# A change to a kernel

A Trainium2 kernel in Tile for eight cores. Each change is traced through the code before it is run; then its result is given, and at the end why.

## The inputs

From the reference program:

~~~python
kernel_name = 'mk_adaln_d1_jaxref_r4_345ef3'
~~~

The reference program's inputs, by name, type and shape, before any split over the cores:

~~~text
L0_attn_x: bfloat16 [16, 512, 256]
L0_attn_w_qkv: bfloat16 [256, 768]
L0_attn_w_proj: bfloat16 [256, 256]
L0_attn_b_proj: bfloat16 [256]
L0_ffn_router_weight: bfloat16 [16, 256]
L0_ffn_router_bias: bfloat16 [16]
L0_ffn_w_gate: bfloat16 [16, 128, 256]
L0_ffn_w_up: bfloat16 [16, 128, 256]
L0_ffn_w_down: bfloat16 [16, 256, 128]
L0_c: bfloat16 [16, 256]
L0_wmod: bfloat16 [256, 1536]
~~~

## The kernel

This version passes the check below.

~~~python
from contextlib import ExitStack
import numpy as np
import concourse.tile as tile
from concourse import mybir
F32 = mybir.dt.float32
BF = mybir.dt.bfloat16
ALU = mybir.AluOpType
AF = mybir.ActivationFunctionType
SHARD = ("core_a", "core_b", "hbm")
GROUPS = [list(range(8))]
NB, S, D, H, E = 2, 512, 256, 16, 16
def input_shard_spec():
    return {
        "L0_attn_x": (SHARD, None, None),
        "L0_c": (SHARD, None),
        "L0_ffn_w_gate": (SHARD, None, None),
        "L0_ffn_w_up": (SHARD, None, None),
        "L0_ffn_w_down": (SHARD, None, None),
    }
def _trig():
    inv = (1.0 / np.float32(10000.0) ** (np.arange(0, 16, 2, dtype=np.float32) / np.float32(16))).astype(np.float32)
    ang = (np.arange(S, dtype=np.float32)[None, :] * inv[:, None]).astype(np.float32)
    c, s = np.cos(ang), np.sin(ang)
    return np.tile(np.concatenate([c, c, s, s], 0), (4, 1)).astype(np.float32)
def _fold():
    r = np.arange(128)
    return ((r[:, None] // 32 == r[None, :] // 32) & (r[:, None] % 16 == r[None, :] % 16)).astype(np.float32)
CHUNKS = [(0, 0), (0, 1), (1, 0), (1, 1)]
def kernel(tc, ins, outs):
    nc = tc.nc
    V, G, A, T = nc.vector, nc.gpsimd, nc.scalar, nc.tensor
    x_in, c_in = ins["L0_attn_x"], ins["L0_c"]
    out = outs[0]
    out_v = out[:, :, :].rearrange("(r b) (c t p) f -> b c t r (p f)", b=2, c=2, t=2, p=128)
    npbf = mybir.dt.np(BF)
    trig_d = nc.inline_tensor(_trig(), name="trig_tab")
    fold_d = nc.inline_tensor(_fold().astype(npbf), name="fold_tab")
    id_d = nc.inline_tensor(np.eye(128, dtype=np.float32), name="ident_tab")
    idb_d = nc.inline_tensor(np.eye(128).astype(npbf), name="identb_tab")
    with ExitStack() as ctx:
        cst = ctx.enter_context(tc.tile_pool(name="cst", bufs=1))
        wrk = ctx.enter_context(tc.tile_pool(name="wrk", bufs=2))
        ppool = ctx.enter_context(tc.tile_pool(name="ppool", bufs=12))
        mw = ctx.enter_context(tc.tile_pool(name="mw", bufs=2))
        dram = ctx.enter_context(tc.tile_pool(name="dram", bufs=1, space=tile.bass.MemoryType.DRAM))
        ps = ctx.enter_context(tc.psum_pool(name="ps", bufs=1))
        xt = [cst.tile([128, 4, D], BF, name=f"xt{b}") for b in range(NB)]
        ct = cst.tile([128, 2, 2], BF, name="ct")
        idf = cst.tile([128, 128], F32, name="idf")
        wmod = cst.tile([128, 2, 1536], BF, name="wmod")
        wqkv = cst.tile([128, 2, 768], BF, name="wqkv")
        trig = cst.tile([128, S], F32, name="trig")
        fold = cst.tile([128, 128], BF, name="fold")
        wmod_v = ins["L0_wmod"][:, :].rearrange("(k p) n -> p k n", p=128)
        wqkv_v = ins["L0_attn_w_qkv"][:, :].rearrange("(k p) n -> p k n", p=128)
        x0_v = x_in[0].rearrange("(t p) f -> p t f", p=128)
        for b in range(NB):
            A.dma_start(out=ct[:, :, b], in_=c_in[b].rearrange("(k p) -> p k", p=128))
        for t2 in range(2):
            nc.sync.dma_start(out=xt[0][:, 2 * t2:2 * t2 + 2], in_=x0_v[:, 2 * t2:2 * t2 + 2])
        A.dma_start(out=wmod[:, :, 0:512], in_=wmod_v[:, :, 0:512])
        nc.sync.dma_start(out=wqkv[:, :, 0:512], in_=wqkv_v[:, :, 0:512])
        idb = cst.tile([128, 128], BF, name="idb")
        nc.sync.dma_start(out=idb[:], in_=idb_d[:, :])
        A.dma_start(out=trig[:], in_=trig_d[:, :])
        nc.sync.dma_start(out=fold[:], in_=fold_d[:, :])
        nc.sync.dma_start(out=idf[:], in_=id_d[:, :])
        nc.sync.dma_start(out=xt[1][:], in_=x_in[1].rearrange("(t p) f -> p t f", p=128))
        nc.sync.dma_start(out=wmod[:, :, 512:1536], in_=wmod_v[:, :, 512:1536])
        nc.sync.dma_start(out=wqkv[:, :, 512:768], in_=wqkv_v[:, :, 512:768])
        wg = cst.tile([128, 2, D], BF, name="wg")
        nc.sync.dma_start(out=wg[:], in_=ins["L0_ffn_w_gate"][:, :, :].rearrange("e i h -> i e h"))
        wu = cst.tile([128, 2, D], BF, name="wu")
        nc.sync.dma_start(out=wu[:], in_=ins["L0_ffn_w_up"][:, :, :].rearrange("e i h -> i e h"))
        wd = cst.tile([128, 2, 2, 128], BF, name="wd")
        for j in range(2):
            nc.sync.dma_start(out=wd[:, j], in_=ins["L0_ffn_w_down"][j].rearrange("(k p) i -> p k i", p=128))
        wproj = cst.tile([128, 2, D], BF, name="wproj")
        nc.sync.dma_start(out=wproj[:], in_=ins["L0_attn_w_proj"][:, :].rearrange("(k p) n -> p k n", p=128))
        bproj = cst.tile([128, D], BF, name="bproj")
        nc.sync.dma_start(out=bproj[:], in_=ins["L0_attn_b_proj"][:].partition_broadcast(128))
        rw = cst.tile([16, D], BF, name="rw")
        nc.sync.dma_start(out=rw[:], in_=ins["L0_ffn_router_weight"][:, :])
        rbias = cst.tile([128, E], BF, name="rbias")
        nc.sync.dma_start(out=rbias[:], in_=ins["L0_ffn_router_bias"][:].partition_broadcast(128))
        wmine = cst.tile([128, 2, 6, 128], BF, name="wmine")
        wall = cst.tile([128, 8, 2, 6, 128], BF, name="wall")
        wall_f = wall[:].rearrange("p r j q i -> p r (j q i)")
        ev = {bc: [dram.tile([8, 128, D], BF, name=f"ev{bc[0]}{bc[1]}{t}") for t in range(2)] for bc in CHUNKS}
        cc = ctx.enter_context(tc.collective(replica_groups=GROUPS, sems=9,
                                             shared_outs=[wall_f] + [t[:] for bc in CHUNKS for t in ev[bc]]))
        wz = cst.tile([128, 512], BF, name="wz")
        V.memset(wz[:], 0.0)
        wps = ps.tile([128, 512], F32, tag="b7", name="wps")
        for i in range(20):
            T.matmul(wps[:], lhsT=wz[:, 0:128], rhs=wz[:], start=True, stop=True)
        mhalf = cst.tile([128, 4], F32, name="mhalf")
        G.memset(mhalf[:], -0.5)
        onesf = cst.tile([128, 128], F32, name="onesf")
        G.memset(onesf[:], 1.0)
        s64 = cst.tile([128, 128], BF, name="s64")
        G.memset(s64[:], 1.0 / 64)
        modT = cst.tile([128, 12, 2], F32, name="modT")
        def layernorm_stats(src4, n, nm):
            st = wrk.tile([128, n, 6], F32, tag=f"st{n}", name=f"st_{nm}")
            mv = wrk.tile([128, n, 2], F32, tag=f"mv{n}", name=f"mv_{nm}")
            rs = wrk.tile([128, n], F32, tag=f"rs{n}", name=f"rs_{nm}")
            for t in range(n):
                V.bn_stats(st[:, t], src4[:, t])
                V.bn_aggr(mv[:, t], st[:, t])
            V.tensor_scalar(rs[:], mv[:, :, 1], 1e-5, None, ALU.add)
            G.tensor_tensor(rs[:], rs[:], mhalf[:, :n], ALU.pow)
            return mv, rs
        parts = cst.tile([128, 2, 3, 2], BF, name="parts")
        def silu_parts():
            th = cst.tile([128, 4], F32, name="th")
            sc = cst.tile([128, 2, 2], F32, name="sc")
            r1 = cst.tile([128, 2, 2], F32, name="r1")
            ctf = ct[:, :, :].rearrange("p k b -> p (k b)")
            A.activation(th[:], ctf, AF.Tanh, scale=0.5)
            rot = rotated_weights()
            next(rot)
            V.tensor_scalar(th[:], th[:], 0.5, 0.5, ALU.mult, ALU.add)
            next(rot)
            V.tensor_mul(sc[:].rearrange("p k b -> p (k b)"), th[:], ctf)
            next(rot)
            V.tensor_copy(parts[:, :, 0], sc[:])
            next(rot)
            V.tensor_sub(r1[:], sc[:], parts[:, :, 0])
            next(rot)
            V.tensor_copy(parts[:, :, 1], r1[:])
            next(rot)
            V.tensor_sub(parts[:, :, 2], r1[:], parts[:, :, 1])
        def modulation(kinds):
            k0, n = kinds[0], len(kinds)
            mps = ps.tile([128, 2 * n, 3, 2], F32, tag="b4", name=f"mps{k0}")
            for i in range(2 * n):
                col = k0 * 256 + i * 128
                for k in range(2):
                    T.matmul(mps[:, i].rearrange("p a b -> p (a b)"), lhsT=wmod[:, k, col:col + 128],
                             rhs=parts[:, k].rearrange("p a b -> p (a b)"), start=k == 0, stop=k == 1)
            V.tensor_reduce(modT[:, 2 * k0:2 * k0 + 2 * n], mps[:].rearrange("p i a b -> p i b a"),
                            mybir.AxisListType.X, ALU.add)
            for i in (1, 4):
                if i in kinds:
                    V.tensor_scalar(modT[:, 2 * i:2 * i + 2], modT[:, 2 * i:2 * i + 2], 1.0, None, ALU.add)
            for i in (2, 5):
                if i in kinds:
                    g = modT[:, 2 * i:2 * i + 2]
                    mag, sgn = (wrk.tile([128, 2, 2], F32, tag=f"{n}", name=f"{n}{i}") for n in ("mag", "sgn"))
                    V.tensor_scalar(sgn[:], g, 0.0, 0.5, ALU.is_ge, ALU.subtract)
                    V.scalar_tensor_tensor(mag[:], g, -1.0, g, ALU.mult, ALU.max)
                    V.tensor_scalar(mag[:], mag[:], 0.25, 2.0, ALU.max, ALU.mult)
                    V.tensor_mul(g, mag[:], sgn[:])
        wqk = cst.tile([128, 2, 32, 32], BF, name="wqk")
        wv4 = wqkv[:, :, 0:512].rearrange("p k (h d) -> p k h d", d=16)
        hT, QT, KT, VV = [], [], [], []
        etag, enum = [0], ["b4", "b5", "b6", "b7"]
        def etile(shape, dt, name):
            etag[0] = (etag[0] + 1) % len(enum)
            return ps.tile(shape, dt, tag=enum[etag[0]], name=name)
        def rotated_weights():
            for k in range(2):
                yield V.tensor_copy(wqk[:, k, :, 0:16], wv4[:, k])
                yield V.tensor_scalar(wqk[:, k, :, 16:24], wv4[:, k, :, 8:16], -1.0, None, ALU.mult)
                yield V.tensor_copy(wqk[:, k, :, 24:32], wv4[:, k, :, 0:8])
        def normed(b, mv, rs):
            hn = wrk.tile([128, 4, D], BF, tag="hn", name=f"hn{b}", bufs=1)
            for t in range(4):
                V.tensor_scalar(hn[:, t], xt[b][:, t], mv[:, t, 0:1], rs[:, t:t + 1], ALU.subtract, ALU.mult)
            return hn
        def project_h(b, hn):
            ht = cst.tile([128, 2, S], BF, name=f"hT{b}")
            for f in range(2):
                pt = etile([128, 4, 128], BF, f"pt{b}{f}")
                for t in range(4):
                    T.transpose(pt[:, t], hn[:, t, f * 128:(f + 1) * 128], idb[:])
                dst = ht[:, f].rearrange("p (t q) -> p t q", t=4)
                if f == 0:
                    A.activation(dst, pt[:], AF.Identity, scale=modT[:, 2 + f, b:b + 1], bias=modT[:, f, b:b + 1])
                else:
                    V.tensor_scalar(dst, pt[:], modT[:, 2 + f, b:b + 1], modT[:, f, b:b + 1], ALU.mult, ALU.add)
            hT.append(ht)
            QT.append(cst.tile([128, 4, S], BF, name=f"QT{b}"))
            KT.append(cst.tile([128, 4, S], BF, name=f"KT{b}"))
        def project_qk(b, g):
            ht = hT[b]
            for qk in range(2):
                p1 = etile([128, S], F32, f"pq{b}{g}{qk}")
                hh = qk * 16 + g * 4
                for k in range(2):
                    T.matmul(p1[:], lhsT=wqk[:, k, hh:hh + 4, :].rearrange("p h d -> p (h d)"),
                             rhs=ht[:, k], start=k == 0, stop=k == 1)
                if qk == 1:
                    V.tensor_mul(KT[b][:, g], p1[:], trig[:])
                else:
                    aq = wrk.tile([128, S], BF, tag="aq", name=f"aq{b}{g}")
                    V.tensor_mul(aq[:], p1[:], trig[:])
                    p2 = etile([128, S], F32, f"pf{b}{g}")
                    T.matmul(p2[:], lhsT=fold[:], rhs=aq[:], start=True, stop=True)
                    A.copy(QT[b][:, g], p2[:])
        def project_v(b):
            ht = hT[b]
            vt = cst.tile([128, 4, H, 17], BF, name=f"V{b}")
            G.memset(vt[:, :, :, 16:17], 1.0)
            for t2 in range(2):
                p1 = etile([128, 2, D], F32, f"pv{b}{t2}")
                for t in range(2):
                    q0 = (t2 * 2 + t) * 128
                    for k in range(2):
                        T.matmul(p1[:, t], lhsT=ht[:, k, q0:q0 + 128], rhs=wqkv[:, k, 512:768],
                                 start=k == 0, stop=k == 1)
                A.copy(vt[:, t2 * 2:t2 * 2 + 2, :, 0:16], p1[:].rearrange("p t (h d) -> p t h d", d=16))
            VV.append(vt)
        gaw, gbb, bgs = [], [], []
        x1 = [cst.tile([128, 4, D], F32, name=f"x1_{b}") for b in range(NB)]
        def gates(b):
            gp = etile([128, 2, D], F32, f"gp{b}")
            for i, kind in enumerate((2, 5)):
                for f in range(2):
                    dg = wrk.tile([128, 128], F32, tag="dg", name=f"dg{b}{i}{f}")
                    V.tensor_scalar(dg[:], idf[:], modT[:, 2 * kind + f, b:b + 1], None, ALU.mult)
                    T.matmul(gp[:, i, f * 128:(f + 1) * 128], lhsT=onesf[:], rhs=dg[:], start=True, stop=True)
            g2 = cst.tile([128, 2, D], F32, name=f"gate{b}")
            A.copy(g2[:], gp[:])
            wp = cst.tile([128, 2, D], BF, name=f"wp{b}")
            for k in range(2):
                V.tensor_mul(wp[:, k], wproj[:, k], g2[:, 0])
            bg = wrk.tile([128, D], F32, tag="bg", name=f"bg{b}")
            V.tensor_mul(bg[:], bproj[:], g2[:, 0])
            bgc = cst.tile([128, D], BF, name=f"bgc{b}")
            G.tensor_copy(bgc[:], bg[:])
            G.tensor_sub(bg[64:128], bg[64:128], bgc[64:128])
            G.tensor_copy(bgc[64:128], bg[64:128])
            bgs.append(bgc)
            gaw.append(wp)
            gbb.append(g2)
        def weights():
            for j in range(2):
                for part in range(2):
                    p1 = etile([128, 3, 128], BF, f"pw{j}{part}")
                    for n in range(3):
                        q = part * 3 + n
                        src = (wg[:, j, (q % 2) * 128:(q % 2 + 1) * 128] if q < 2 else
                               wu[:, j, (q % 2) * 128:(q % 2 + 1) * 128] if q < 4 else wd[:, j, q % 2])
                        T.transpose(p1[:, n], src, idb[:])
                    V.tensor_copy(wmine[:, j, part * 3:part * 3 + 3], p1[:])
            inc = cc.remote_dma_broadcast_einops(wall_f, wmine[:].rearrange("p j q i -> p (j q i)"),
                                                 remote_sem=cc.sems[0], repeat="R p f -> S p R f")
            cc.wait_inc(cc.sems[0], inc, acquire=[wall_f])
        rwT = cst.tile([128, 2, E], F32, name="rwT")
        rbias_f = cst.tile([128, E], F32, name="rbias_f")
        gs8 = cst.tile([128, 2, 8], F32, name="gs8")
        G.memset(gs8[:], -1e30)
        def router_weights():
            p1 = etile([128, 2, E], BF, "prw")
            for f in range(2):
                T.transpose(p1[:, f], rw[:, f * 128:(f + 1) * 128], idb[0:16, 0:16])
            V.tensor_copy(rwT[:], p1[:])
            V.tensor_copy(rbias_f[:], rbias[:])
        h2b, cbc, P, where = {}, {}, {}, {}
        recs = cst.tile([128, 8, H], F32, name="recs")
        def bursts_of(c):
            if c == 0:
                return [[(0, 0, 256, 0), (1, 128, 128, 256)]]
            return [[(0, 256, 256, 0), (1, 256, 256, 256)], [(2, 256, 256, 0), (3, 384, 128, 256)]]
        for c in range(2):
            for n, bu in enumerate(bursts_of(c)):
                for kt, q0, nq, off in bu:
                    where[c, kt] = (n, q0, off)
        def scores(b, c, g):
            for n, bu in enumerate(bursts_of(c)):
                used = bu[-1][3] + bu[-1][2]
                s = pS.tile([128, 4, 512], F32, tag="s", name=f"s{b}{c}{g}{n}")
                for kt, q0, nq, off in bu:
                    for i in range(4):
                        T.matmul(s[:, i, off:off + nq], lhsT=KT[b][32 * i:32 * i + 32, g, kt * 128:(kt + 1) * 128],
                                 rhs=QT[b][32 * i:32 * i + 32, g, q0:q0 + nq], start=True, stop=True)
                p = ppool.tile([128, 4, 512], BF, tag="P", name=f"P{b}{c}{g}{n}")
                A.activation(p[:, :, :used], s[:, :, :used], AF.Exp, scale=0.25)
                for kt, q0, nq, off in bu:
                    if kt >= 2 * c:
                        d = off + kt * 128 - q0
                        G.affine_select(p[:, :, d:d + 128], p[:, :, d:d + 128], [[0, 4], [1, 128]],
                                        ALU.is_ge, 0.0, base=0, channel_multiplier=-1)
                P[b, c, g, n] = p
        def chain(b, c):
            hf = wrk.tile([128, 2, 256], F32, tag="h2f", name=f"h2f{b}{c}")
            hb = wrk.tile([128, 2, 256], BF, tag="h2b", name=f"h2b{b}{c}", bufs=4)
            sg = wrk.tile([128, 2, E], F32, tag="r_sg", name=f"r_sg{b}{c}")
            for tt in range(2):
                qt = 2 * c + tt
                mt = f"b{4 + tt}"
                pv = ps.tile([128, H, 17], F32, tag=mt, name=f"pv{b}{qt}")
                for h in range(H):
                    g, i = divmod(h, 4)
                    for kt in range(qt + 1):
                        n, q0, off = where[c, kt]
                        d = off + qt * 128 - q0
                        T.matmul(pv[:, h], lhsT=P[b, c, g, n][:, i, d:d + 128], rhs=VV[b][:, kt, h],
                                 start=kt == 0, stop=kt == qt)
                rec = recs[:, 4 * b + qt]
                V.reciprocal(rec, pv[:, :, 16])
                o = wrk.tile([128, H, 16], BF, tag="o", name=f"o{b}{qt}")
                V.tensor_mul(o[:], pv[:, :, 0:16], rec.unsqueeze(2).to_broadcast([128, H, 16]))
                ot_ps = ps.tile([128, 2, 128], BF, tag=mt, name=f"otp{b}{qt}")
                of = o[:].rearrange("p h d -> p (h d)")
                for f in range(2):
                    T.transpose(ot_ps[:, f], of[:, f * 128:(f + 1) * 128], idb[:])
                ot = wrk.tile([128, 2, 128], BF, tag="ot", name=f"ot{b}{qt}")
                A.copy(ot[:], ot_ps[:])
                pj = ps.tile([128, 1, D], F32, tag=mt, name=f"pj{b}{qt}")
                T.matmul(pj[:, 0], lhsT=idb[:], rhs=xt[b][:, qt], start=True, stop=False)
                T.matmul(pj[:, 0], lhsT=s64[:], rhs=bgs[b][:], start=False, stop=False)
                for f in range(2):
                    T.matmul(pj[:, 0], lhsT=ot[:, f], rhs=gaw[b][:, f], start=False, stop=f == 1)
                mv, rs = layernorm_stats(pj, 1, f"f{b}{qt}")
                A.copy(x1[b][:, qt], pj[:, 0])
                h2n = wrk.tile([128, D], F32, tag="h2n", name=f"h2n{b}{qt}")
                V.tensor_scalar(h2n[:], pj[:, 0], mv[:, 0, 0:1], rs[:, 0:1], ALU.subtract, ALU.mult)
                hp = ps.tile([128, 2, 128], F32, tag=mt, name=f"hp{b}{qt}")
                for f in range(2):
                    T.transpose(hp[:, f], h2n[:, f * 128:(f + 1) * 128], idf[:])
                for f in range(2):
                    A.activation(hf[:, f, tt * 128:(tt + 1) * 128], hp[:, f], AF.Identity,
                                 scale=modT[:, 8 + f, b:b + 1], bias=modT[:, 6 + f, b:b + 1])
                lp = ps.tile([128, E], F32, tag=mt, name=f"lp{b}{qt}")
                for f in range(2):
                    T.matmul(lp[:], lhsT=hf[:, f, tt * 128:(tt + 1) * 128], rhs=rwT[:, f], start=f == 0, stop=f == 1)
                A.activation(sg[:, tt], lp[:], AF.Exp, scale=-1.0)
                G.tensor_copy(hb[:, :, tt * 128:(tt + 1) * 128], hf[:, :, tt * 128:(tt + 1) * 128])
            h2b[b, c] = hb
            def small(shape, nm, dt=F32):
                return wrk.tile(shape, dt, tag=f"r_{nm}", name=f"r_{nm}{b}{c}")
            V.tensor_scalar(sg[:], sg[:], 1.0, None, ALU.add)
            V.reciprocal(sg[:], sg[:])
            ss = small([128, 8, 4], "ss")
            V.tensor_add(ss[:].rearrange("p (t g) d -> p t (g d)", t=2), sg[:],
                         rbias_f[:].unsqueeze(1).to_broadcast([128, 2, E]))
            mx, s3 = small([128, 8, 2], "mx"), small([128, 8, 3], "s3")
            V.tensor_tensor(mx[:], ss[:, :, 0:2], ss[:, :, 2:4], ALU.max)
            V.tensor_add(s3[:, :, 0:2], ss[:, :, 0:2], ss[:, :, 2:4])
            V.tensor_add(s3[:, :, 2:3], mx[:, :, 0:1], mx[:, :, 1:2])
            V.tensor_reduce(gs8[:, :, 0:4], s3[:].rearrange("p (t g) d -> p t g d", t=2), mybir.AxisListType.X, ALU.max)
            g8, t8 = small([128, 2, 8], "g8"), small([128, 2, 8], "t8")
            pen, mk = small([128, 2, 4], "pen"), small([128, 2, E], "mk")
            wr, wsum = small([128, 2, E], "wr"), small([128, 2], "ws")
            for tt in range(2):
                V.max(g8[:, tt], gs8[:, tt])
            for tt in range(2):
                V.tensor_scalar(pen[:, tt], gs8[:, tt, 0:4], g8[:, tt, 1:2], -1e9, ALU.is_lt, ALU.mult)
            V.tensor_add(mk[:].rearrange("p t (g d) -> p (t g) d", d=4), ss[:],
                         pen[:].rearrange("p t g -> p (t g)").unsqueeze(2).to_broadcast([128, 8, 4]))
            for tt in range(2):
                V.max(t8[:, tt], mk[:, tt])
            for tt in range(2):
                V.scalar_tensor_tensor(wr[:, tt], mk[:, tt], t8[:, tt, 3:4], sg[:, tt], ALU.is_ge, ALU.mult,
                                       accum_out=wsum[:, tt:tt + 1])
            V.tensor_scalar(wsum[:], wsum[:], 1e-20, None, ALU.add)
            V.reciprocal(wsum[:], wsum[:])
            wb = small([128, 2, E], "wb", BF)
            for tt in range(2):
                V.tensor_scalar(wb[:, tt], wr[:, tt], wsum[:, tt:tt + 1], 1.25, ALU.mult, ALU.mult)
            cd = dram.tile([16, 256], BF, name=f"cd{b}{c}")
            for tt in range(2):
                nc.sync.dma_start(out=cd[:, tt * 128:(tt + 1) * 128].rearrange("e p -> p e"), in_=wb[:, tt])
            cb = mw.tile([128, E, 256], BF, tag="cb", name=f"cb{b}{c}", bufs=2)
            nc.sync.dma_start(out=cb[:].rearrange("p e q -> p (e q)"),
                              in_=cd[:].rearrange("e q -> (e q)").partition_broadcast(128))
            cbc[b, c] = cb
        def moe(b, c, slots, acc_tag):
            hb, cb = h2b[b, c], cbc[b, c]
            acc = ps.tile([128, 2, D], F32, tag=acc_tag, name=f"acc{b}{c}")
            e = 0
            while e < E:
                slot = slots(e)
                n, gp, up = slot
                for q, dst in enumerate((gp, up)):
                    for j in range(n):
                        for k in range(2):
                            T.matmul(dst[:, j * 256:(j + 1) * 256], lhsT=wall[:, (e + j) // 2, (e + j) % 2, q * 2 + k],
                                     rhs=hb[:, k], start=k == 0, stop=k == 1)
                w = n * 256
                tn = mw.tile([128, 512], F32, tag="tn", name=f"tn{b}{c}{e}")
                A.activation(tn[:, :w], gp, AF.Tanh, scale=0.5)
                a1 = mw.tile([128, 512], F32, tag="a1", name=f"a1{b}{c}{e}")
                V.scalar_tensor_tensor(a1[:, :w], tn[:, :w], 1.0, gp, ALU.add, ALU.mult)
                a2 = mw.tile([128, 512], BF, tag="a2", name=f"a2{b}{c}{e}", bufs=3)
                V.tensor_mul(a2[:, :w], a1[:, :w], up)
                a3 = mw.tile([128, 512], BF, tag="a3", name=f"a3{b}{c}{e}", bufs=3)
                G.tensor_mul(a3[:, :w], a2[:, :w], cb[:, e:e + n].rearrange("p e q -> p (e q)"))
                for j in range(n):
                    for tt in range(2):
                        T.matmul(acc[:, tt], lhsT=a3[:, j * 256 + tt * 128:j * 256 + (tt + 1) * 128],
                                 rhs=wall[:, (e + j) // 2, (e + j) % 2, 4:6].rearrange("p a i -> p (a i)"),
                                 start=(e == 0 and j == 0 and tt == 0), stop=(e + j == E - 1), skip_group_check=True)
                e += n
            yt = wrk.tile([128, 2, D], F32, tag="yt", name=f"yt{b}{c}", bufs=1)
            V.tensor_mul(yt[:], acc[:], gbb[b][:, 1:2].to_broadcast([128, 2, D]))
            mo = wrk.tile([128, 2, D], BF, tag="mo", name=f"mo{b}{c}", bufs=4)
            V.tensor_add(mo[:], yt[:], x1[b][:, 2 * c:2 * c + 2])
            for tt in range(2):
                e, sem = ev[b, c][tt], cc.sems[1 + 2 * CHUNKS.index((b, c)) + tt]
                inc = cc.remote_dma_broadcast_einops(e[:], mo[:, tt], remote_sem=sem, repeat="R p f -> S R p f")
                cc.wait_inc(sem, inc, acquire=[e[:]])
                nc.sync.dma_start(out=out_v[b, c, tt], in_=e[:].rearrange("r p f -> r (p f)"))
        def one_bank(e):
            t = ps.tile([128, 512], F32, tag="b6", name=f"gu{nc.get_next_instruction_name()}")
            return 1, t[:, 0:256], t[:, 256:512]
        with tc.manual_schedule(engines={mybir.EngineType.DVE}):
            st0 = layernorm_stats(xt[0], 4, "a0")
            silu_parts()
            hn0 = normed(0, *st0)
            modulation([0, 1])
            project_h(0, hn0)
            st1 = layernorm_stats(xt[1], 4, "a1")
        psS = ExitStack()
        pS = psS.enter_context(tc.psum_pool(name="pS", bufs=1))
        for g in range(4):
            project_qk(0, g)
            scores(0, 0, g)
        project_v(0)
        modulation([2, 3, 4, 5])
        gates(0)
        weights()
        router_weights()
        enum[:] = ["b6", "b7"]
        project_h(1, normed(1, *st1))
        for g in range(4):
            project_qk(1, g)
            scores(0, 1, g)
            if g == 1:
                chain(0, 0)
        project_v(1)
        gates(1)
        for g in range(4):
            scores(1, 0, g)
        chain(0, 1)
        for g in range(4):
            scores(1, 1, g)
        chain(1, 0)
        chain(1, 1)
        psS.close()
        pW = ctx.enter_context(tc.psum_pool(name="pW", bufs=1, reuse_waits="tile"))
        turn = [0]
        def two_banks(late):
            def slots(e):
                turn[0] = (turn[0] + 1) % (3 if late else 2)
                pool, a = ((ps, 4), (pW, 0), (pW, 2))[turn[0] if late else 1 + turn[0]]
                g, u = (pool.tile([128, 512], F32, tag=f"{'b' if pool is ps else 'w'}{a + i}",
                                  name=f"gu{i}{nc.get_next_instruction_name()}") for i in range(2))
                return 2, g[:], u[:]
            return slots
        moe(0, 0, lambda e: one_bank(e) if e < 8 else two_banks(False)(e), "b7")
        moe(0, 1, two_banks(False), "b6")
        moe(1, 0, two_banks(True), "b7")
        moe(1, 1, two_banks(True), "b6")
~~~

## The check

Each version is built for the chip and then run in the instruction-level simulator with its race detector on. The run must end, and the outputs must be finite and agree with the reference within bounds. A version can fail by a data race, a semaphore race, a deadlock, NaN or inf, wrong values, a read of memory that it has not written, or a refusal by the build. The simulator fills memory that was never written with NaN and refuses most reads of bytes that still belong to an earlier tile. Tile gives a tile its slot at its first write; tiles of one tag take their slots in the order in which the code first writes them, while other ready work may be reordered; a deadlock over slots is found when the kernel is built. The race detector takes semaphore waits and drains, with what follows from them, as order. Queue order serves between TensorE's matmuls and transposes, except in the row-tile case below; on another engine it does not order a compute instruction's write after an earlier compute instruction's read, whatever the distance. It also counts as data races, when nothing orders them, two engines on one PSUM bank and 32-partition quadrant, reads included; two matmuls from different row tiles of one tiling mode into one bank and quadrant; and two Pool instructions in which different Q7 cores both read or both write the same 16 partitions, the cores being counted from each operand's start partition. A wait on an engine's compute instruction covers its earlier compute instructions. Most reads of SBUF or PSUM bytes last written under another tensor's name are refused, padding included.

## Change 1, to the kernel above

~~~diff
--- before.py
+++ after.py
@@ -31,7 +31,7 @@
     V, G, A, T = nc.vector, nc.gpsimd, nc.scalar, nc.tensor
     x_in, c_in = ins["L0_attn_x"], ins["L0_c"]
     out = outs[0]
-    out_v = out[:, :, :].rearrange("(r b) (c t p) f -> b c t r (p f)", b=2, c=2, t=2, p=128)
+    out_v = out[:, :, :].rearrange("(r b) (c t p) f -> b c t p r f", b=2, c=2, t=2, p=128)
     npbf = mybir.dt.np(BF)
     trig_d = nc.inline_tensor(_trig(), name="trig_tab")
     fold_d = nc.inline_tensor(_fold().astype(npbf), name="fold_tab")
@@ -40,16 +40,17 @@
     with ExitStack() as ctx:
         cst = ctx.enter_context(tc.tile_pool(name="cst", bufs=1))
         wrk = ctx.enter_context(tc.tile_pool(name="wrk", bufs=2))
-        ppool = ctx.enter_context(tc.tile_pool(name="ppool", bufs=12))
-        mw = ctx.enter_context(tc.tile_pool(name="mw", bufs=2))
+        ppool = ctx.enter_context(tc.tile_pool(name="ppool", bufs=1))
+        early = ExitStack()
+        erl = early.enter_context(tc.tile_pool(name="erl", bufs=1))
         dram = ctx.enter_context(tc.tile_pool(name="dram", bufs=1, space=tile.bass.MemoryType.DRAM))
         ps = ctx.enter_context(tc.psum_pool(name="ps", bufs=1))
         xt = [cst.tile([128, 4, D], BF, name=f"xt{b}") for b in range(NB)]
         ct = cst.tile([128, 2, 2], BF, name="ct")
         idf = cst.tile([128, 128], F32, name="idf")
-        wmod = cst.tile([128, 2, 1536], BF, name="wmod")
-        wqkv = cst.tile([128, 2, 768], BF, name="wqkv")
-        trig = cst.tile([128, S], F32, name="trig")
+        wmod = erl.tile([128, 2, 1536], BF, name="wmod")
+        wqkv = erl.tile([128, 2, 768], BF, name="wqkv")
+        trig = erl.tile([128, S], F32, name="trig")
         fold = cst.tile([128, 128], BF, name="fold")
         wmod_v = ins["L0_wmod"][:, :].rearrange("(k p) n -> p k n", p=128)
         wqkv_v = ins["L0_attn_w_qkv"][:, :].rearrange("(k p) n -> p k n", p=128)
@@ -68,11 +69,11 @@
         nc.sync.dma_start(out=xt[1][:], in_=x_in[1].rearrange("(t p) f -> p t f", p=128))
         nc.sync.dma_start(out=wmod[:, :, 512:1536], in_=wmod_v[:, :, 512:1536])
         nc.sync.dma_start(out=wqkv[:, :, 512:768], in_=wqkv_v[:, :, 512:768])
-        wg = cst.tile([128, 2, D], BF, name="wg")
+        wg = erl.tile([128, 2, D], BF, name="wg")
         nc.sync.dma_start(out=wg[:], in_=ins["L0_ffn_w_gate"][:, :, :].rearrange("e i h -> i e h"))
-        wu = cst.tile([128, 2, D], BF, name="wu")
+        wu = erl.tile([128, 2, D], BF, name="wu")
         nc.sync.dma_start(out=wu[:], in_=ins["L0_ffn_w_up"][:, :, :].rearrange("e i h -> i e h"))
-        wd = cst.tile([128, 2, 2, 128], BF, name="wd")
+        wd = erl.tile([128, 2, 2, 128], BF, name="wd")
         for j in range(2):
             nc.sync.dma_start(out=wd[:, j], in_=ins["L0_ffn_w_down"][j].rearrange("(k p) i -> p k i", p=128))
         wproj = cst.tile([128, 2, D], BF, name="wproj")
@@ -86,12 +87,13 @@
         wmine = cst.tile([128, 2, 6, 128], BF, name="wmine")
         wall = cst.tile([128, 8, 2, 6, 128], BF, name="wall")
         wall_f = wall[:].rearrange("p r j q i -> p r (j q i)")
-        ev = {bc: [dram.tile([8, 128, D], BF, name=f"ev{bc[0]}{bc[1]}{t}") for t in range(2)] for bc in CHUNKS}
+        ev = {(b, c): [cst.tile([128, 8, D], BF, name=f"ev{b}{c}{t}") if b == 1 else
+                       dram.tile([8, 128, D], BF, name=f"ev{b}{c}{t}") for t in range(2)] for b, c in CHUNKS}
         cc = ctx.enter_context(tc.collective(replica_groups=GROUPS, sems=9,
                                              shared_outs=[wall_f] + [t[:] for bc in CHUNKS for t in ev[bc]]))
-        wz = cst.tile([128, 512], BF, name="wz")
+        wz = erl.tile([128, 512], BF, name="wz")
         V.memset(wz[:], 0.0)
-        wps = ps.tile([128, 512], F32, tag="b7", name="wps")
+        wps = ps.tile([128, 512], F32, tag="acc", name="wps")
         for i in range(20):
             T.matmul(wps[:], lhsT=wz[:, 0:128], rhs=wz[:], start=True, stop=True)
         mhalf = cst.tile([128, 4], F32, name="mhalf")
@@ -133,7 +135,7 @@
             V.tensor_sub(parts[:, :, 2], r1[:], parts[:, :, 1])
         def modulation(kinds):
             k0, n = kinds[0], len(kinds)
-            mps = ps.tile([128, 2 * n, 3, 2], F32, tag="b4", name=f"mps{k0}")
+            mps = ps.tile([128, 2 * n, 3, 2], F32, tag="x", name=f"mps{k0}", bufs=3)
             for i in range(2 * n):
                 col = k0 * 256 + i * 128
                 for k in range(2):
@@ -152,25 +154,23 @@
                     V.scalar_tensor_tensor(mag[:], g, -1.0, g, ALU.mult, ALU.max)
                     V.tensor_scalar(mag[:], mag[:], 0.25, 2.0, ALU.max, ALU.mult)
                     V.tensor_mul(g, mag[:], sgn[:])
-        wqk = cst.tile([128, 2, 32, 32], BF, name="wqk")
+        wqk = erl.tile([128, 2, 32, 32], BF, name="wqk")
         wv4 = wqkv[:, :, 0:512].rearrange("p k (h d) -> p k h d", d=16)
         hT, QT, KT, VV = [], [], [], []
-        etag, enum = [0], ["b4", "b5", "b6", "b7"]
         def etile(shape, dt, name):
-            etag[0] = (etag[0] + 1) % len(enum)
-            return ps.tile(shape, dt, tag=enum[etag[0]], name=name)
+            return ps.tile(shape, dt, tag="x", name=name, bufs=3)
         def rotated_weights():
             for k in range(2):
                 yield V.tensor_copy(wqk[:, k, :, 0:16], wv4[:, k])
                 yield V.tensor_scalar(wqk[:, k, :, 16:24], wv4[:, k, :, 8:16], -1.0, None, ALU.mult)
                 yield V.tensor_copy(wqk[:, k, :, 24:32], wv4[:, k, :, 0:8])
         def normed(b, mv, rs):
-            hn = wrk.tile([128, 4, D], BF, tag="hn", name=f"hn{b}", bufs=1)
+            hn = erl.tile([128, 4, D], BF, tag="hn", name=f"hn{b}")
             for t in range(4):
                 V.tensor_scalar(hn[:, t], xt[b][:, t], mv[:, t, 0:1], rs[:, t:t + 1], ALU.subtract, ALU.mult)
             return hn
         def project_h(b, hn):
-            ht = cst.tile([128, 2, S], BF, name=f"hT{b}")
+            ht = erl.tile([128, 2, S], BF, name=f"hT{b}")
             for f in range(2):
                 pt = etile([128, 4, 128], BF, f"pt{b}{f}")
                 for t in range(4):
@@ -194,7 +194,7 @@
                 if qk == 1:
                     V.tensor_mul(KT[b][:, g], p1[:], trig[:])
                 else:
-                    aq = wrk.tile([128, S], BF, tag="aq", name=f"aq{b}{g}")
+                    aq = erl.tile([128, S], BF, tag="aq", name=f"aq{b}{g}", bufs=2)
                     V.tensor_mul(aq[:], p1[:], trig[:])
                     p2 = etile([128, S], F32, f"pf{b}{g}")
                     T.matmul(p2[:], lhsT=fold[:], rhs=aq[:], start=True, stop=True)
@@ -258,7 +258,7 @@
                 T.transpose(p1[:, f], rw[:, f * 128:(f + 1) * 128], idb[0:16, 0:16])
             V.tensor_copy(rwT[:], p1[:])
             V.tensor_copy(rbias_f[:], rbias[:])
-        h2b, cbc, P, where = {}, {}, {}, {}
+        h2b, cbc, cb_dma, P, where = {}, {}, {}, {}, {}
         recs = cst.tile([128, 8, H], F32, name="recs")
         def bursts_of(c):
             if c == 0:
@@ -268,32 +268,35 @@
             for n, bu in enumerate(bursts_of(c)):
                 for kt, q0, nq, off in bu:
                     where[c, kt] = (n, q0, off)
+        sturn = [0]
         def scores(b, c, g):
-            for n, bu in enumerate(bursts_of(c)):
-                used = bu[-1][3] + bu[-1][2]
-                s = pS.tile([128, 4, 512], F32, tag="s", name=f"s{b}{c}{g}{n}")
-                for kt, q0, nq, off in bu:
-                    for i in range(4):
-                        T.matmul(s[:, i, off:off + nq], lhsT=KT[b][32 * i:32 * i + 32, g, kt * 128:(kt + 1) * 128],
-                                 rhs=QT[b][32 * i:32 * i + 32, g, q0:q0 + nq], start=True, stop=True)
-                p = ppool.tile([128, 4, 512], BF, tag="P", name=f"P{b}{c}{g}{n}")
-                A.activation(p[:, :, :used], s[:, :, :used], AF.Exp, scale=0.25)
-                for kt, q0, nq, off in bu:
-                    if kt >= 2 * c:
-                        d = off + kt * 128 - q0
-                        G.affine_select(p[:, :, d:d + 128], p[:, :, d:d + 128], [[0, 4], [1, 128]],
-                                        ALU.is_ge, 0.0, base=0, channel_multiplier=-1)
-                P[b, c, g, n] = p
+            for hp in range(2):
+                for n, bu in enumerate(bursts_of(c)):
+                    used = bu[-1][3] + bu[-1][2]
+                    sturn[0] ^= 1
+                    s = pS.tile([128, 2, 512], F32, tag=f"s{sturn[0]}", name=f"s{b}{c}{g}{hp}{n}")
+                    for kt, q0, nq, off in bu:
+                        for i in range(2):
+                            r = 64 * hp + 32 * i
+                            T.matmul(s[:, i, off:off + nq], lhsT=KT[b][r:r + 32, g, kt * 128:(kt + 1) * 128],
+                                     rhs=QT[b][r:r + 32, g, q0:q0 + nq], start=True, stop=True)
+                    p = ppool.tile([128, 2, used], BF, tag=f"P{c}", name=f"P{b}{c}{g}{hp}{n}", bufs=8 if c == 0 else 16)
+                    A.activation(p[:], s[:, :, :used], AF.Exp, scale=0.25)
+                    for kt, q0, nq, off in bu:
+                        if kt >= 2 * c:
+                            d = off + kt * 128 - q0
+                            G.affine_select(p[:, :, d:d + 128], p[:, :, d:d + 128], [[0, 2], [1, 128]],
+                                            ALU.is_ge, 0.0, base=0, channel_multiplier=-1)
+                    P[b, c, 2 * g + hp, n] = p
         def chain(b, c):
             hf = wrk.tile([128, 2, 256], F32, tag="h2f", name=f"h2f{b}{c}")
             hb = wrk.tile([128, 2, 256], BF, tag="h2b", name=f"h2b{b}{c}", bufs=4)
             sg = wrk.tile([128, 2, E], F32, tag="r_sg", name=f"r_sg{b}{c}")
             for tt in range(2):
                 qt = 2 * c + tt
-                mt = f"b{4 + tt}"
-                pv = ps.tile([128, H, 17], F32, tag=mt, name=f"pv{b}{qt}")
+                pv = ps.tile([128, H, 17], F32, tag="x", bufs=3, name=f"pv{b}{qt}")
                 for h in range(H):
-                    g, i = divmod(h, 4)
+                    g, i = divmod(h, 2)
                     for kt in range(qt + 1):
                         n, q0, off = where[c, kt]
                         d = off + qt * 128 - q0
@@ -303,13 +306,13 @@
                 V.reciprocal(rec, pv[:, :, 16])
                 o = wrk.tile([128, H, 16], BF, tag="o", name=f"o{b}{qt}")
                 V.tensor_mul(o[:], pv[:, :, 0:16], rec.unsqueeze(2).to_broadcast([128, H, 16]))
-                ot_ps = ps.tile([128, 2, 128], BF, tag=mt, name=f"otp{b}{qt}")
+                ot_ps = ps.tile([128, 2, 128], BF, tag="x", bufs=3, name=f"otp{b}{qt}")
                 of = o[:].rearrange("p h d -> p (h d)")
                 for f in range(2):
                     T.transpose(ot_ps[:, f], of[:, f * 128:(f + 1) * 128], idb[:])
                 ot = wrk.tile([128, 2, 128], BF, tag="ot", name=f"ot{b}{qt}")
-                A.copy(ot[:], ot_ps[:])
-                pj = ps.tile([128, 1, D], F32, tag=mt, name=f"pj{b}{qt}")
+                V.tensor_copy(ot[:], ot_ps[:])
+                pj = ps.tile([128, 1, D], F32, tag="x", bufs=3, name=f"pj{b}{qt}")
                 T.matmul(pj[:, 0], lhsT=idb[:], rhs=xt[b][:, qt], start=True, stop=False)
                 T.matmul(pj[:, 0], lhsT=s64[:], rhs=bgs[b][:], start=False, stop=False)
                 for f in range(2):
@@ -318,13 +321,13 @@
                 A.copy(x1[b][:, qt], pj[:, 0])
                 h2n = wrk.tile([128, D], F32, tag="h2n", name=f"h2n{b}{qt}")
                 V.tensor_scalar(h2n[:], pj[:, 0], mv[:, 0, 0:1], rs[:, 0:1], ALU.subtract, ALU.mult)
-                hp = ps.tile([128, 2, 128], F32, tag=mt, name=f"hp{b}{qt}")
+                hp = ps.tile([128, 2, 128], F32, tag="x", bufs=3, name=f"hp{b}{qt}")
                 for f in range(2):
                     T.transpose(hp[:, f], h2n[:, f * 128:(f + 1) * 128], idf[:])
                 for f in range(2):
                     A.activation(hf[:, f, tt * 128:(tt + 1) * 128], hp[:, f], AF.Identity,
                                  scale=modT[:, 8 + f, b:b + 1], bias=modT[:, 6 + f, b:b + 1])
-                lp = ps.tile([128, E], F32, tag=mt, name=f"lp{b}{qt}")
+                lp = ps.tile([128, E], F32, tag="x", bufs=3, name=f"lp{b}{qt}")
                 for f in range(2):
                     T.matmul(lp[:], lhsT=hf[:, f, tt * 128:(tt + 1) * 128], rhs=rwT[:, f], start=f == 0, stop=f == 1)
                 A.activation(sg[:, tt], lp[:], AF.Exp, scale=-1.0)
@@ -364,49 +367,56 @@
             cd = dram.tile([16, 256], BF, name=f"cd{b}{c}")
             for tt in range(2):
                 nc.sync.dma_start(out=cd[:, tt * 128:(tt + 1) * 128].rearrange("e p -> p e"), in_=wb[:, tt])
-            cb = mw.tile([128, E, 256], BF, tag="cb", name=f"cb{b}{c}", bufs=2)
-            nc.sync.dma_start(out=cb[:].rearrange("p e q -> p (e q)"),
+            cb = mw.tile([128, E, 256], BF, tag="cb", name=f"cb{b}{c}", bufs=3)
+            cb_dma[b, c] = nc.sync.dma_start(out=cb[:].rearrange("p e q -> p (e q)"),
                               in_=cd[:].rearrange("e q -> (e q)").partition_broadcast(128))
             cbc[b, c] = cb
-        def moe(b, c, slots, acc_tag):
+        def moe(b, c, tiles, slots, acc_tag="acc"):
             hb, cb = h2b[b, c], cbc[b, c]
-            acc = ps.tile([128, 2, D], F32, tag=acc_tag, name=f"acc{b}{c}")
+            q0, w = tiles[0] * 128, len(tiles) * 128
+            nm = f"{b}{c}{tiles[0]}"
+            acc = ps.tile([128, len(tiles), D], F32, tag=acc_tag, bufs=3 if acc_tag == "x" else 1, name=f"acc{nm}")
             e = 0
             while e < E:
-                slot = slots(e)
-                n, gp, up = slot
+                n, gp, up = slots(w)
                 for q, dst in enumerate((gp, up)):
                     for j in range(n):
                         for k in range(2):
-                            T.matmul(dst[:, j * 256:(j + 1) * 256], lhsT=wall[:, (e + j) // 2, (e + j) % 2, q * 2 + k],
-                                     rhs=hb[:, k], start=k == 0, stop=k == 1)
-                w = n * 256
-                tn = mw.tile([128, 512], F32, tag="tn", name=f"tn{b}{c}{e}")
-                A.activation(tn[:, :w], gp, AF.Tanh, scale=0.5)
-                a1 = mw.tile([128, 512], F32, tag="a1", name=f"a1{b}{c}{e}")
-                V.scalar_tensor_tensor(a1[:, :w], tn[:, :w], 1.0, gp, ALU.add, ALU.mult)
-                a2 = mw.tile([128, 512], BF, tag="a2", name=f"a2{b}{c}{e}", bufs=3)
-                V.tensor_mul(a2[:, :w], a1[:, :w], up)
-                a3 = mw.tile([128, 512], BF, tag="a3", name=f"a3{b}{c}{e}", bufs=3)
-                G.tensor_mul(a3[:, :w], a2[:, :w], cb[:, e:e + n].rearrange("p e q -> p (e q)"))
+                            mm = T.matmul(dst[:, j * w:(j + 1) * w], lhsT=wall[:, (e + j) // 2, (e + j) % 2, q * 2 + k],
+                                          rhs=hb[:, k, q0:q0 + w], start=k == 0, stop=k == 1)
+                            if q + j + k == 0:
+                                tc.add_manual_dep(mm.ins, cb_dma[b, c].ins.name, mybir.DependencyInfo(
+                                    mybir.DependencyClass.Sync, mybir.DependencyReason.DATA), reason="routing weights")
+                m = n * w
+                tn = mw.tile([128, 512], F32, tag="tn", name=f"tn{nm}{e}")
+                A.activation(tn[:, :m], gp, AF.Tanh, scale=0.5)
+                a1 = mw.tile([128, 512], F32, tag="a1", name=f"a1{nm}{e}")
+                V.scalar_tensor_tensor(a1[:, :m], tn[:, :m], 1.0, gp, ALU.add, ALU.mult)
+                a2 = mw.tile([128, 512], BF, tag="a2", name=f"a2{nm}{e}", bufs=3)
+                V.tensor_mul(a2[:, :m], a1[:, :m], up)
+                a3 = mw.tile([128, 512], BF, tag="a3", name=f"a3{nm}{e}", bufs=3)
+                eng = V if last_piece == (b, c, tiles[-1]) and e + 2 * n >= E else G
+                eng.tensor_mul(a3[:, :m].rearrange("p (e q) -> p e q", q=w), a2[:, :m].rearrange("p (e q) -> p e q", q=w),
+                               cb[:, e:e + n, q0:q0 + w])
                 for j in range(n):
-                    for tt in range(2):
-                        T.matmul(acc[:, tt], lhsT=a3[:, j * 256 + tt * 128:j * 256 + (tt + 1) * 128],
+                    for i in range(len(tiles)):
+                        T.matmul(acc[:, i], lhsT=a3[:, j * w + i * 128:j * w + (i + 1) * 128],
                                  rhs=wall[:, (e + j) // 2, (e + j) % 2, 4:6].rearrange("p a i -> p (a i)"),
-                                 start=(e == 0 and j == 0 and tt == 0), stop=(e + j == E - 1), skip_group_check=True)
+                                 start=(e == 0 and j == 0 and i == 0), stop=(e + j == E - 1), skip_group_check=True)
                 e += n
-            yt = wrk.tile([128, 2, D], F32, tag="yt", name=f"yt{b}{c}", bufs=1)
-            V.tensor_mul(yt[:], acc[:], gbb[b][:, 1:2].to_broadcast([128, 2, D]))
-            mo = wrk.tile([128, 2, D], BF, tag="mo", name=f"mo{b}{c}", bufs=4)
-            V.tensor_add(mo[:], yt[:], x1[b][:, 2 * c:2 * c + 2])
-            for tt in range(2):
-                e, sem = ev[b, c][tt], cc.sems[1 + 2 * CHUNKS.index((b, c)) + tt]
-                inc = cc.remote_dma_broadcast_einops(e[:], mo[:, tt], remote_sem=sem, repeat="R p f -> S R p f")
-                cc.wait_inc(sem, inc, acquire=[e[:]])
-                nc.sync.dma_start(out=out_v[b, c, tt], in_=e[:].rearrange("r p f -> r (p f)"))
-        def one_bank(e):
-            t = ps.tile([128, 512], F32, tag="b6", name=f"gu{nc.get_next_instruction_name()}")
-            return 1, t[:, 0:256], t[:, 256:512]
+            nt = len(tiles)
+            yt = wrk.tile([128, nt, D], F32, tag=f"yt{nt}", name=f"yt{nm}", bufs=1)
+            V.tensor_mul(yt[:], acc[:], gbb[b][:, 1:2].to_broadcast([128, nt, D]))
+            mo = wrk.tile([128, nt, D], BF, tag=f"mo{nt}", name=f"mo{nm}", bufs=3 if nt == 2 else 2)
+            t0 = 2 * c + tiles[0]
+            V.tensor_add(mo[:], yt[:], x1[b][:, t0:t0 + nt])
+            for i, tt in enumerate(tiles):
+                d, sem = ev[b, c][tt], cc.sems[1 + 2 * CHUNKS.index((b, c)) + tt]
+                inc = cc.remote_dma_broadcast_einops(d[:], mo[:, i], remote_sem=sem,
+                                                     repeat="R p f -> S p R f" if b == 1 else "R p f -> S R p f")
+                cc.wait_inc(sem, inc, acquire=[d[:]])
+                nc.sync.dma_start(out=out_v[b, c, tt], in_=d[:] if b == 1 else d[:].rearrange("r p f -> p r f"))
+        last_piece = (1, 1, 1)
         with tc.manual_schedule(engines={mybir.EngineType.DVE}):
             st0 = layernorm_stats(xt[0], 4, "a0")
             silu_parts()
@@ -424,15 +434,16 @@
         gates(0)
         weights()
         router_weights()
-        enum[:] = ["b6", "b7"]
         project_h(1, normed(1, *st1))
         for g in range(4):
             project_qk(1, g)
             scores(0, 1, g)
-            if g == 1:
-                chain(0, 0)
         project_v(1)
         gates(1)
+        early.close()
+        mw = ctx.enter_context(tc.tile_pool(name="mw", bufs=2, reuse_waits="tile"))
+        with tc.high_priority(offset=110):
+            chain(0, 0)
         for g in range(4):
             scores(1, 0, g)
         chain(0, 1)
@@ -442,16 +453,20 @@
         chain(1, 1)
         psS.close()
         pW = ctx.enter_context(tc.psum_pool(name="pW", bufs=1, reuse_waits="tile"))
-        turn = [0]
-        def two_banks(late):
-            def slots(e):
-                turn[0] = (turn[0] + 1) % (3 if late else 2)
-                pool, a = ((ps, 4), (pW, 0), (pW, 2))[turn[0] if late else 1 + turn[0]]
-                g, u = (pool.tile([128, 512], F32, tag=f"{'b' if pool is ps else 'w'}{a + i}",
-                                  name=f"gu{i}{nc.get_next_instruction_name()}") for i in range(2))
-                return 2, g[:], u[:]
-            return slots
-        moe(0, 0, lambda e: one_bank(e) if e < 8 else two_banks(False)(e), "b7")
-        moe(0, 1, two_banks(False), "b6")
-        moe(1, 0, two_banks(True), "b7")
-        moe(1, 1, two_banks(True), "b6")
+        turn, count = [0], [0]
+        def gu(w):
+            count[0] += 1
+            if count[0] <= 8:
+                t = ps.tile([128, 512], F32, tag="x", bufs=3, name=f"gu{count[0]}")
+                return 1, t[:, 0:w], t[:, w:2 * w]
+            turn[0] = (turn[0] + 1) % 3
+            if turn[0] == 2:
+                g, u = (ps.tile([128, 512], F32, tag="x", bufs=3, name=f"gu{count[0]}{i}") for i in range(2))
+            else:
+                g, u = (pW.tile([128, 512], F32, tag=f"w{2 * turn[0] + i}", name=f"gu{count[0]}{i}") for i in range(2))
+            return 512 // w, g[:], u[:]
+        moe(0, 0, [0, 1], gu)
+        moe(0, 1, [0, 1], gu)
+        moe(1, 0, [0, 1], gu)
+        moe(1, 1, [0], gu)
+        moe(1, 1, [1], gu)
~~~

### Trace

1. The hunks, in order.
 - `out_v` becomes `b c t p r f`.
 - `ppool` goes to bufs=1 with per-tag bufs. `mw` leaves the top and a new pool `erl` opens there under the stack `early`.
 - `wmod`, `wqkv`, `trig`, `wg`, `wu`, `wd`, `wz`, `wqk`, `hn`, `hT`, `aq` move to `erl`.
 - `ev` for b=1 becomes SBUF `[128, 8, D]`.
 - PSUM tags b4..b7 become "x" (3 slots) and "acc" (1).
 - `scores` works on head pairs, with tags s0/s1 and P0 (8)/P1 (16).
 - `chain` takes x tiles, maps heads by `divmod(h, 2)`, and copies `ot` on VectorE.
 - `cb` has 3 slots. `moe` takes tile lists, a manual dependency, and VectorE for the last two `a3`.
 - `early.close()` comes after `gates(1)`, then `mw` opens with `reuse_waits="tile"`. `chain(0, 0)` moves there under high priority.
 - `gu` replaces `one_bank` and `two_banks`.

2. PSUM space. Tag x has 3 banks and acc has 1. In `pS`, s0 and s1 are `[128, 2, 512]` F32, two banks each: 4. The total is 8. After `psS.close()`, `pW` uses w0..w3: `turn` 0 gives w0,w1, `turn` 1 gives w2,w3, and `turn` 2 goes to x. Every x tile fits 2 KiB (`[128, 2, D]` F32 is 2048 bytes exactly). Eight banks suffice.

3. Row tiles in `scores`. Could two row tiles write one bank unordered?
 - In one s tile, `s[:, i]` is bank i and the rows are `64 * hp + 32 * i`. For hp=0, bank 0 takes only row tile 0 and bank 1 only row tile 32, for both kt of a burst.
 - For c=0 the trips alternate s1 (hp 0), s0 (hp 1), s1 again for the next g. For c=1, hp0/n0 is s1, hp0/n1 is s0, and hp1/n0 is s1 again, now with row tile 64 in the bank that row tile 0 wrote.
 - Between those stands `A.activation(p[:], s[:, :, :used], ...)`, which waits for the old matmuls. The new tile's first matmul waits for that activation's release. The chain of waits orders the two row tiles, so TensorE queue order is not leaned on.

4. P tiles. For c=0, `used` = 256+128 = 384, and there are 4×2 = 8 tiles per b. For c=1 there are 16 per b, with used 512 and 384.
 - Does `scores(1, 0, g)` find slots? P0's 8 tiles of b=0 are read by `chain(0, 0)`, now written before it. P1's 16 are read by `chain(0, 1)`, before `scores(1, 1, g)`. No tile waits on a later reader.
 - Key: h = 4g+2hp+i, so `divmod(h, 2)` gives (2g+hp, i), matching `P[b, c, 2 * g + hp, n]`. h=0 gives (0,0), h=7 gives (3,1), that is g=1, hp=1, i=1; h=15 gives (7,1).
 - Reads: qt=3, kt=3 gives d = 256+384-384 = 256, ending at 384 = used. The activation writes all of `p`, so no padding is read.

5. `erl` lifetime. Is any of its tiles read after `early.close()`?
 - `wmod` ends with `modulation([2,3,4,5])`; `wg/wu/wd` end in `weights()`, whose broadcast sends `wmine` from `cst`.
 - `trig`, `aq`, `wqk` end in `project_qk(1, 3)`; `hT[1]` and `wqkv` end in `project_v(1)`. `wz` feeds only the warm-up matmuls.
 - `chain` reads `xt`, `bgs`, `gaw`, `modT`, `idb`, `idf`, all outside `erl`. Nothing reads it later.
 - `erl` is the last SBUF pool open when it closes; those opened after it are DRAM and PSUM. `mw` reuses its bytes with `reuse_waits="tile"`, the form `pW` already has. The closures name `mw` only when called, after its assignment.

6. SBUF total, roughly: `cst` about 89 KB with the new 16 KB of `ev`, `wrk` 25 KB, `ppool` 8×1536 + 16×2048 = 45,056. `mw` is 3×8192 + 8192 + 6144 = 38,912 and `erl` about 27.6 KB, the two sharing space. About 198,300 bytes in all. The Trainium skill's SBUF page gives about 208 KiB usable (212,992), a margin of some 14 KB.

7. Ring x: could code order plus high priority lock?
 - In `chain`, `pv`, `ot_ps`, `pj`, `hp`, `lp` each need only predecessors, and all release within the chain.
 - First writes on x follow code order, so `chain(0, 0)` follows `gp1`, which needs no chain result.
 - `gu` takes one x slot for its first 8 calls, later two of three. `acc` is on another tag, so two are always obtainable.

8. `cb` with 3 slots: cb(1,1) reuses cb(0,0) and waits for `moe(0, 0)`. Does `moe(0, 0)` need cb(1,1)? Its x tiles come after those of `chain(1, 1)`, but that chain's PSUM tiles need no `cb`. Its manual dependency is on `cb_dma[0, 0]`. No cycle arises, and the former two slots waited more. The dependency's arguments follow `add_manual_dep(from_inst, to_inst.name, ...)`, with the matmul depending on an earlier DMA.

9. `moe` arithmetic.
 - w=256: the first 8 calls give n=1, `t[:, 0:256]` and `t[:, 256:512]`; calls 9 to 12 give n=2, e=8..14, closing at 16. All later calls give 512 // w.
 - w=128: n=4, `dst[:, j*128:(j+1)*128]`, e = 0, 4, 8, 12. `stop=(e + j == E - 1)` meets 15.
 - Each gate or up group finishes its k pair before the next start in the bank. `acc` starts once at e=j=i=0; i=1 then finds its bits clear and overwrites, which the Trainium skill's PSUM page allows for disjoint columns.
 - `cb[:, e:e + n, q0:q0 + w]` for tile [1] is columns 128..255, matching `hb[:, k, 128:256]`. The VectorE product for e=8 and 12 has SBUF operands and is legal. `last_piece` is set before the first call.

10. One acc slot: `acc(0,1)`'s first matmul waits for `yt` of `moe(0, 0)` to read. That is a delay only, since `yt` needs none of the later matmuls.

11. Output. `mo[:, i]` is `[128, D]`. "S p R f" into `[128, 8, D]` has the form already used for `wall_f`; b=0 keeps "S R p f". `out_v[b, c, tt]` is [128, 8, 256]; `d[:]` matches, and the DRAM side is viewed as `r p f -> p r f`.
 - Semaphore index 1+2*chunk+tt: `moe(1, 1, [0])` uses 7 and `[1]` uses 8, each once, out of nine.
 - `x1[b][:, t0:t0 + nt]` takes t0 = 2 and 3 for the split pieces.
 - `mo2` has 3 slots for 3 tiles and `mo1` 2 for 2, so no send buffer is reused.
 - `ev` sits in `cst`, so no other tile lives in its bytes when a peer writes. The read follows `acquire=[d[:]]`.

12. `V.tensor_copy(ot[:], ot_ps[:])` reads bf16 from PSUM into SBUF. That is legal at element alignment.

13. Weighing. No place led to a fault. The riskiest new access is `cb` and the other `mw` tiles landing on former `erl` bytes; the pool's `reuse_waits="tile"` after the last `hT` reader closes it. Next is the SBUF `ev`, closed by `cc.wait_inc(sem, inc, acquire=[d[:]])`. Some doubt stays with builder calls such as `high_priority`, whose inner working is not visible. The forecast is that the version will pass.

Verdict before the run: it passes the check (chance of passing: 80 in 100).

### Result

The version passed the check.

## Why change 1 passed

A near version deadlocked:

~~~text
concourse.bass_interp.DeadlockException: Deadlock detected!
Tile P01311_841 (needed by I-842, InstActivation from kernel.py::283) is waiting for a slot of tag 'P' of pool 'ppool' (bufs=15); all of that tag's slots are held by P01000_532, P01001_539, P01010_548, P01011_555, P01100_576, P01101_583, P01110_592, P01111_599, P01200_774, P01201_781, P01210_790, P01211_797, P01300_818, P01301_825, P01310_834.
Tile s10010_892 (needed by I-893, InstMatmult from kernel.py::280) is waiting for a slot of tag 's0' of pool 'pS' (bufs=1); all of that tag's slots are held by s01311_836.
[cut]
~~~

From that version to this one (the hunks that bear on the fault; 6 others are left out):

~~~diff
--- before.py
+++ after.py
@@ -41,6 +41,7 @@
         cst = ctx.enter_context(tc.tile_pool(name="cst", bufs=1))
         wrk = ctx.enter_context(tc.tile_pool(name="wrk", bufs=2))
-        ppool = ctx.enter_context(tc.tile_pool(name="ppool", bufs=15))
-        mw = ctx.enter_context(tc.tile_pool(name="mw", bufs=2))
+        ppool = ctx.enter_context(tc.tile_pool(name="ppool", bufs=1))
+        early = ExitStack()
+        erl = early.enter_context(tc.tile_pool(name="erl", bufs=1))
         dram = ctx.enter_context(tc.tile_pool(name="dram", bufs=1, space=tile.bass.MemoryType.DRAM))
         ps = ctx.enter_context(tc.psum_pool(name="ps", bufs=1))
@@ -280,6 +281,6 @@
                             T.matmul(s[:, i, off:off + nq], lhsT=KT[b][r:r + 32, g, kt * 128:(kt + 1) * 128],
                                      rhs=QT[b][r:r + 32, g, q0:q0 + nq], start=True, stop=True)
-                    p = ppool.tile([128, 2, 512], BF, tag="P", name=f"P{b}{c}{g}{hp}{n}")
-                    A.activation(p[:, :, :used], s[:, :, :used], AF.Exp, scale=0.25)
+                    p = ppool.tile([128, 2, used], BF, tag=f"P{c}", name=f"P{b}{c}{g}{hp}{n}", bufs=8 if c == 0 else 16)
+                    A.activation(p[:], s[:, :, :used], AF.Exp, scale=0.25)
                     for kt, q0, nq, off in bu:
                         if kt >= 2 * c:
@@ -438,8 +439,10 @@
             project_qk(1, g)
             scores(0, 1, g)
-            if g == 1:
-                chain(0, 0)
         project_v(1)
         gates(1)
+        early.close()
+        mw = ctx.enter_context(tc.tile_pool(name="mw", bufs=2, reuse_waits="tile"))
+        with tc.high_priority(offset=110):
+            chain(0, 0)
         for g in range(4):
             scores(1, 0, g)
~~~

The place most likely to break is the count of live P tiles. For c=1, `scores` writes 4 groups × 2 head pairs × 2 bursts = 16 tiles per b. `chain(0, 1)` is written after all of them, and its `pv` matmuls for qt=3 read every one. In the code they follow those for qt=2, whose last two heads read the sixteenth, and the message shows all fifteen earlier tiles still held while the sixteenth waits.

The near version had one tag `P` with `bufs=15`. The message lists 15 holders, from P01000_532 to P01310_834, all b=0, c=1. Tile P01311_841 is the sixteenth. The c=0 tiles are no longer among the holders. s01311_836 keeps tag `s0` because its Exp has no destination, so s10010_892 waits as well. The build finds the cycle, so nothing reaches a chip.

The line that prevents it is `tag=f"P{c}"` with `bufs=8 if c == 0 else 16`. The split also carries the move of `chain(0, 0)` behind `scores(0, 1, g)`: 8 c=0 tiles and 16 c=1 tiles can then be live together, 24, which the two tags hold exactly. Later, `scores(1, 0, g)` and `scores(1, 1, g)` reuse slots whose readers, `chain(0, 0)` and `chain(0, 1)`, are written earlier.

The deciding rule, that a slot stays held until its tile's readers are done, agrees with the message, which names the holders but not their readers.

The trace in hindsight. Step 4 decided it: it counts 8 and 16 tiles per b, matches them to the two tags, and finds each reuse behind an earlier-written reader. In step 8 the direction of the dependency ("the matmul depending on an earlier DMA") was a guess, as the printed signature does not say which instruction waits. Step 5's placement of `mw` on the `erl` bytes and step 13's doubt about `high_priority` rested on unseen builder code; the result settles both for the build and the simulator.

To carry over. When a change splits tiles or moves their consumer behind further producers, count per tag the tiles that must be live together before any of them can be released, and compare that with `bufs`; one slot short deadlocks at build.
